# A change to a kernel

A Trainium2 kernel in Tile. Each change is traced through the code before it is run; then its result is given, and at the end why.

## The inputs

From the reference program:

~~~python
kernel_name = 'mk_prb_d1_jaxref_r4_db5d02'
~~~

The reference program's inputs, by name, type and shape:

~~~text
L0_attn_x: float32 [2, 2048, 256]
L0_attn_time_decay: float32 [256]
L0_attn_time_mix_k: float32 [1, 1, 256]
L0_attn_time_mix_v: float32 [1, 1, 256]
L0_attn_time_mix_r: float32 [1, 1, 256]
L0_attn_Wk: float32 [256, 256]
L0_attn_Wv: float32 [256, 256]
L0_attn_Wr: float32 [256, 256]
L0_attn_Wo: float32 [256, 256]
L0_attn_ln_g: float32 [256]
L0_attn_ln_b: float32 [256]
L0_ffn_W1: float32 [8, 256, 1024]
L0_ffn_b1: float32 [8, 1024]
L0_ffn_W2: float32 [8, 1024, 256]
L0_ffn_b2: float32 [8, 256]
L0_ffn_Wr: float32 [256, 8]
L0_ffn_br: float32 [8]
~~~

## The kernel

This version passes the check below. Lines that stand in the diff are not repeated here, as marked.

~~~python
from contextlib import ExitStack
import concourse.bass as bass
import concourse.tile as tile
from concourse import mybir
from concourse.bass import ts
from concourse.masks import make_identity
from concourse._compat import with_exitstack
F32 = mybir.dt.float32
BF16 = mybir.dt.bfloat16
F16 = mybir.dt.float16
I32 = mybir.dt.int32
AF = mybir.ActivationFunctionType
ALU = mybir.AluOpType
AX = mybir.AxisListType
PSUM = bass.MemoryType.PSUM
DRAM = bass.MemoryType.DRAM
SP = mybir.EngineType.SP
LN_EPS = 1e-5
DEN_EPS = 1e-8
FLT_MAX = 3.4028234663852886e38
@with_exitstack
def rwkv_moe_block(
    ctx: ExitStack,
    tc: tile.TileContext,
    x: bass.AP,
    time_decay: bass.AP,
    time_mix_k: bass.AP,
    time_mix_v: bass.AP,
    time_mix_r: bass.AP,
    wkT: bass.AP,
    wvT: bass.AP,
    wrT: bass.AP,
    woT: bass.AP,
    ln_g: bass.AP,
    ln_b: bass.AP,
    w1: bass.AP,
    b1: bass.AP,
    w2: bass.AP,
    b2: bass.AP,
    w_router: bass.AP,
    b_router: bass.AP,
    out: bass.AP,
):
    nc = tc.nc
    P = 128
    B, T, C = x.shape
    E, _, H = w1.shape
    K = 2
    NC = C // P
    NH = H // P
    TB = 512
    NS = TB // P
    NTOK = B * T
    NB = NTOK // TB
    BPS = T // TB
    NT = NTOK // P
    NU = K * NT + E - 1
    NSING = E + 1
    NPAIR = (NU - NSING) // 2
    assert 2 * NPAIR + NSING == NU
    NW = NPAIR + NSING
# ... lines 62 to 77 stand in the diff
    ps_t = ctx.enter_context(tc.tile_pool(name="ps_t", bufs=2, space=PSUM))
    table = dram.tile([NTOK, ROW], F32, name="table")
# ... lines 80 to 88 stand in the diff
    def load_x(b):
        t = rpool.tile([P, NS, C], F32, tag="x", bufs=NB - 1, name=f"x_{b}")
        if b:
            nc.sync.dma_start(t, x_t[:, ts(b, NS), :])
        else:
            for i in range(NS):
                nc.sync.dma_start(t[:, i, :], x_t[:, i, :])
        xts.append(t)
    load_x(0)
    NV = 6
    n_rows = E * NH + NV * NC
    rows = rpool.tile([n_rows, P], F32, bufs=1, name="rows")
    vectors = (
        time_decay,
        time_mix_k.rearrange("a b c -> (a b c)"),
        time_mix_v.rearrange("a b c -> (a b c)"),
        time_mix_r.rearrange("a b c -> (a b c)"),
        ln_g,
        ln_b,
    )
    nc.sync.dma_start(rows[0 : E * NH, :], b1.rearrange("e (c p) -> (e c) p", p=P))
# ... lines 110 to 123 stand in the diff
    wk_sb, wv_sb, wrr_sb, wo_sb = attn_w
    ident = const.tile([P, P], F32, name="ident")
    make_identity(nc, ident)
    upper = const.tile([P, P], BF16, name="upper")
    nc.gpsimd.memset(upper, 1.0)
    nc.gpsimd.affine_select(
        out=upper, in_=upper, compare_op=ALU.is_gt, fill=0.0, base=0,
        pattern=[[1, P]], channel_multiplier=-1,
    )
    power = rout.tile([P, HT], F32, name="power")
# ... lines 134 to 140 stand in the diff
    nc.vector.memset(ones, 1.0)
    restart = rout.tile([P, E, NT], F32, name="restart")
    nc.vector.memset(restart, 1.0)
    nc.vector.memset(restart[:, :, 0:1], 0.0)
    restart3 = rout.tile([P, 3, E], F32, name="restart3")
    nc.vector.memset(restart3, 1.0)
    nc.vector.memset(restart3[:, :, 0:1], 0.0)
    def count(nm, n, dtype=F32, base=0, step=1, chan=0, pool=rout):
        t = pool.tile([P, n], dtype, name=nm)
        nc.gpsimd.iota(
            t, [[step, n]], base=base, channel_multiplier=chan,
            allow_small_or_imprecise_dtypes=True,
        )
# ... lines 154 to 162 stand in the diff
    lo_iota, hi_iota = ramp("lo_iota", P), ramp("hi_iota", NU)
    e_iota = count("e_iota", E)
    k_iota = count("k_iota", KMAX)
    s_iota = count("s_iota", NSING, base=NSING - 1, step=-1)
    u_iota = count("u_iota", NSING, base=2 * NPAIR)
    token = count("token", NT, F32, base=-NTOK // 2, step=P, chan=1)
    rest_row = rout.tile([P, NU], F32, name="rest_row")
    nc.gpsimd.iota(
        rest_row[:, 0 : NU - 1].rearrange("p (a b) -> p a b", b=2), [[0, NU // 2], [P, 2]],
        base=NTOK, channel_multiplier=1, allow_small_or_imprecise_dtypes=True,
    )
    nc.gpsimd.iota(
        rest_row[:, NU - 1 : NU], [[0, 1]], base=NTOK, channel_multiplier=1,
        allow_small_or_imprecise_dtypes=True,
    )
    less = rout.tile([P, NU], F32, name="less")
    nc.gpsimd.tensor_scalar(less, rest_row, float(-NTOK // 2), 0.0, ALU.add, ALU.add)
# ... lines 180 to 222 stand in the diff
                nc.scalar.activation(x2[:, t, :], xt[:, t, :], AF.Identity, bias=m, scale=r)
        nc.sync.dma_start(table_t[:, ts(b, NS), 0:C], x2)
    x2Ts = [None] * NB
# ... lines 226 to 233 stand in the diff
            nc.gpsimd.tensor_copy(xaT[:, :, 0:1], xaTs[b - 1][:, :, TB : TB + 1])
        for c in range(NC):
            tp = ps_t.tile([P, TB], F32, tag="pt", name=f"tp_{b}_{c}")
            for t in range(NS):
                nc.tensor.transpose(tp[:, ts(t, P)], x2[:, t, ts(c, P)], ident)
            nc.scalar.copy(x2T[:, c, :], tp)
            nc.scalar.activation(
                xaT[:, c, 1 : TB + 1], tp, AF.Identity, bias=vec(5, c), scale=vec(4, c)
# ... lines 242 to 290 stand in the diff
    def be(ap):
# ... lines 292 to 321 stand in the diff
    nc.vector.tensor_copy(cols, colp)
    b1cols = dram.tile([E, P, NH], F32, name="b1cols")
# ... lines 324 to 375 stand in the diff
    )
# ... lines 377 to 394 stand in the diff
    nc.tensor.matmul(pre[:, 1, :], ones, hot_flat, start=True, stop=True)
    diff = rt("diff", (P, NT))
    nc.gpsimd.tensor_tensor(diff, m2, m1, ALU.subtract)
    e2 = rt("e2", (P, NT))
# ... lines 399 to 404 stand in the diff
    nc.vector.tensor_tensor_scan(
        cum_flat, restart.rearrange("p e t -> p (e t)"), pre[:, 1, :], 0.0, ALU.mult, ALU.add
    )
    ni = rt("ni", (P, 3, E), I32)
    nc.vector.tensor_copy(ni[:, 0, :], cum[:, :, NT - 1])
    rank = rt("rank", (P, E, NT))
    rank_flat = rank.rearrange("p e t -> p (e t)")
    nc.vector.tensor_tensor(rank_flat, cum_flat, pre[:, 1, :], ALU.subtract)
    nc.vector.tensor_scalar(ni[:, 1, :], ni[:, 0, :], 8, None, ALU.logical_shift_right)
    nc.vector.tensor_scalar(ni[:, 2, :], ni[:, 0, :], 2 * P - 1, None, ALU.bitwise_and)
    nc.vector.tensor_tensor(rank_flat, rank_flat, pre[:, 0, :], ALU.add)
    fhs = rt("fhs", (P, 3, E))
    rem = rt("rem", (P, E))
    nc.vector.tensor_copy(fhs[:, 0, :], ni[:, 1, :])
    nc.vector.tensor_copy(rem, ni[:, 2, :])
    g1 = rt("g1", (P, NT))
    nc.vector.reciprocal(g1, tot)
    nc.vector.tensor_scalar(fhs[:, 1, :], rem, float(P + 1), None, ALU.is_ge)
    nc.vector.scalar_tensor_tensor(
        fhs[:, 2, :], rem, 1.0, fhs[:, 1, :], ALU.is_ge, ALU.subtract
    )
    fcum = rt("fcum", (P, 3, E))
    nc.vector.tensor_tensor_scan(
        fcum.rearrange("p a e -> p (a e)"), restart3.rearrange("p a e -> p (a e)"),
        fhs.rearrange("p a e -> p (a e)"), 0.0, ALU.mult, ALU.add,
    )
    fbef = rt("fbef", (P, 3, E))
    nc.vector.tensor_tensor(fbef, fcum, fhs, ALU.subtract)
    full = fcum[:, 0, E - 1 : E]
    base_h = rt("base_h", (P, E))
    nc.vector.tensor_scalar(base_h, fbef[:, 1, :], full, float(2 * P), ALU.add, ALU.mult)
    base_s = rt("base_s", (P, E))
    nc.vector.tensor_scalar(
        base_s, fbef[:, 2, :], float(-P), float(P * (NU - 1)), ALU.mult, ALU.add
    )
    base_f = rt("base_f", (P, E))
    nc.vector.tensor_scalar(base_f, fbef[:, 0, :], float(2 * P), None, ALU.mult)
    thr = rt("thr", (P, E))
    nc.vector.tensor_scalar(thr, fhs[:, 0, :], float(2 * P), None, ALU.mult)
    nc.vector.tensor_tensor(base_h, base_h, base_s, ALU.subtract)
    nc.vector.tensor_tensor(base_h, base_h, fhs[:, 1, :], ALU.mult)
    nc.vector.tensor_tensor(base_h, base_h, base_s, ALU.add)
    delta = rt("delta", (P, E))
    nc.vector.scalar_tensor_tensor(
        delta, fcum[:, 0, :], float(-2 * P), base_h, ALU.mult, ALU.add
    )
    pos = rt("pos", (P, E, NT))
    nc.vector.tensor_tensor(pos, rank, be(thr), ALU.is_ge)
# ... lines 453 to 459 stand in the diff
    nc.gpsimd.tensor_tensor(r1, hot1, bt(g1), ALU.mult)
    nc.gpsimd.tensor_tensor(r2, hot2, bt(g2), ALU.mult)
    rw = rt("rw", (P, NT, 2 * E))
    nc.gpsimd.tensor_tensor(rw[:, :, 0:E], r2, r1, ALU.add)
    nc.gpsimd.tensor_copy(rw[:, :, E : 2 * E], bt(sd2))
    nc.sync.dma_start(table_t[:, :, C:ROW], rw)
    posk = rt("posk", (P, K, NT))
    for k, h in enumerate((hot1, hot2)):
        at = rt(f"at{k}", tag=("score", "rest")[k])
        nc.vector.tensor_tensor(at, pos.rearrange("p e t -> p t e"), h, ALU.mult)
        nc.vector.tensor_reduce(posk[:, k, :], at, AX.X, ALU.add)
    posi = rt("posi", (P, K * NT), I32)
    nc.vector.tensor_copy(posi, posk.rearrange("p k t -> p (k t)"))
    half = rt("half", (P, 2, K * NT), I32)
    nc.vector.tensor_scalar(half[:, 0, :], posi, P - 1, None, ALU.bitwise_and)
    nc.vector.tensor_scalar(half[:, 1, :], posi, 7, None, ALU.logical_shift_right)
    lohi = rt("lohi", (P, 2, K * NT), F16)
    nc.vector.tensor_copy(lohi, half)
    lo, hi = lohi[:, 0, :], lohi[:, 1, :]
    whose_i = const.tile([P, NW], I32, name="whose_i")
    mine = const.tile([P, NW, E], F32, name="mine")
    def holds(nm, places, limits):
        n, k = places.shape[1], limits.shape[1]
        c = rt(f"{nm}_c", (P, n, k))
        nc.vector.tensor_tensor(
            c, places.unsqueeze(2).to_broadcast([P, n, k]),
            limits.unsqueeze(1).to_broadcast([P, n, k]), ALU.is_ge,
        )
        r = rt(f"{nm}_r", (P, n))
        nc.vector.tensor_reduce(r, c, AX.X, ALU.add)
        return r
    def experts_of_places():
        limits = rt("limits", (P, 2, E))
        nc.vector.tensor_copy(limits[:, 0, :], fcum[:, 0, :])
        nc.vector.tensor_scalar(limits[:, 1, :], fcum[:, 1, :], full, None, ALU.add)
        by_pair = holds("by_pair", k_iota, limits.rearrange("p a e -> p (a e)"))
        by_single = holds("by_single", s_iota, fcum[:, 2, :])
        after = rt("after", (P, KMAX))
        nc.vector.tensor_scalar(after, k_iota, full, float(-E), ALU.is_ge, ALU.mult)
        nc.vector.tensor_tensor(by_pair, by_pair, after, ALU.add)
        whose = rt("whose", (P, NW))
        nc.vector.tensor_copy(whose[:, 0:NPAIR], by_pair[:, 0:NPAIR])
        split = rt("split", (P, NSING))
        used = rt("used", (P, 1))
        nc.vector.tensor_scalar(used, limits[:, 1, E - 1 : E], 2.0, None, ALU.mult)
        nc.vector.tensor_scalar(split, u_iota, used, None, ALU.is_lt)
        n = KMAX - NPAIR
        part = rt("part", (P, 2 * n))
        nc.vector.tensor_copy(
            part.rearrange("p (a b) -> p a b", b=2),
            by_pair[:, NPAIR:KMAX].unsqueeze(2).to_broadcast([P, n, 2]),
        )
        part = part[:, 0:NSING]
        nc.vector.tensor_tensor(part, part, by_single, ALU.subtract)
        nc.vector.tensor_tensor(part, part, split, ALU.mult)
        nc.vector.tensor_tensor(whose[:, NPAIR:NW], part, by_single, ALU.add)
        nc.vector.tensor_scalar_min(whose, whose, float(E - 1))
        nc.vector.tensor_copy(whose_i, whose)
        nc.vector.tensor_tensor(
            mine, whose.unsqueeze(2).to_broadcast([P, NW, E]),
            e_iota.unsqueeze(1).to_broadcast([P, NW, E]), ALU.is_equal,
        )
# ... lines 522 to 555 stand in the diff
    nc.vector.tensor_tensor(empty, invs[:, 0, :], less, ALU.mult)
    row = rt("row", (P, NU))
    nc.vector.tensor_tensor(row, invs[:, 1, :], empty, ALU.subtract)
    into = const.tile([P, NU], I32, name="into")
# ... lines 560 to 582 stand in the diff
        if o == 0:
            zs[b] = a1.tile([P, NC, TB], F32, tag="z", name=f"z_{b}")
        d, n = before[o]
        er = kvr[b][:, 2, o, :]
        dn = a1.tile([P, TB], F32, tag="dn", name=f"dn_{b}_{o}")
        nc.vector.tensor_scalar(dn, d, DEN_EPS, None, ALU.add)
        nc.vector.scalar_tensor_tensor(dn, er, 1.0, dn, ALU.add, ALU.mult)
        nc.vector.reciprocal(dn, dn)
        nc.vector.tensor_tensor(zs[b][:, o, :], n, dn, ALU.mult)
    def attended(b):
        z = zs[b]
        o_sb = a1.tile([P, NS, C], F32, tag="o_sb", name=f"o_sb_{b}")
        for t in range(NS):
            op = ps_a.tile([P, C], F32, tag="pa", name=f"op_{b}_{t}")
            for c in range(NC):
                nc.tensor.matmul(
                    op, z[:, c, ts(t, P)], wo_sb[:, c, :], start=(c == 0), stop=(c == NC - 1)
                )
            nc.scalar.copy(o_sb[:, t, :], op)
        return o_sb
    seq = []
    for i in range(NSING):
        seq += [NPAIR - 1 - i, NPAIR + i]
    SW = len(seq)
    seq += list(range(NPAIR - NSING - 1, -1, -1))
    assert len(seq) == NW and seq[SW] < NFULL
# ... lines 609 to 631 stand in the diff
        rows_of[s] = []
        for i, u in enumerate(units(seq[s])):
            g = gpool.tile([P, ROW], F32, tag=f"xg{i}", name=f"xg_{s}_{i}")
            nc.gpsimd.indirect_dma_start(
                out=g, out_offset=None, in_=table,
                in_offset=bass.IndirectOffsetOnAxis(ap=frm[:, u : u + 1], axis=0),
                bounds_check=NTOK - 1,
            )
            rows_of[s].append(g)
    def unnorm(s):
        if s >= NW:
            return
        gates[s] = []
        for i, g in enumerate(rows_of[s]):
            nc.vector.tensor_scalar(
                g[:, 0:C], g[:, 0:C], g[:, C + E : C + E + 1], None, ALU.mult
            )
        for i, g in enumerate(rows_of[s]):
            gm = small.tile([P, E], F32, tag=f"gm{i}", name=f"gm_{s}_{i}")
            nc.vector.tensor_tensor(gm, g[:, C : C + E], mine[:, seq[s], :], ALU.mult)
            gate = small.tile([P, 1], F32, tag=f"gate{i}", bufs=3, name=f"gate_{s}_{i}")
            nc.vector.tensor_reduce(gate, gm, AX.X, ALU.add)
            gates[s].append(gate)
    def turn(s):
        if s >= NW:
            return
        n = len(rows_of[s]) * P
        xp = ps_t.tile([P, NC, n], F32, tag="pt", name=f"xp_{s}")
        for i, g in enumerate(rows_of[s]):
            for c in range(NC):
                nc.tensor.transpose(xp[:, c, ts(i, P)], g[:, ts(c, P)], ident)
# ... lines 663 to 669 stand in the diff
        for j in range(NH):
            hp = ps_h.tile([P, n], F32, tag="ph", name=f"hp_{s}_{j}")
            for c in range(NC):
                nc.tensor.matmul(
                    hp, w1_sb[:, c, ts(j, P)], xT[:, c, :], start=(c == 0), stop=(c == NC - 1)
                )
            h = hpool.tile([P, 2 * P], F32, tag="h", name=f"h_{s}_{j}")
            nc.scalar.activation(h[:, 0:n], hp, AF.Relu, bias=b1_sb[:, j : j + 1])
# ... lines 678 to 684 stand in the diff
            nc.tensor.matmul(
                yp, hs[j][:, ts(i, P)], w2_sb[:, j, :], start=(j == 0), stop=(j == NH - 1)
            )
        y = gpool.tile([P, C], F32, tag="y", bufs=5, name=f"y_{s}_{i}")
        nc.vector.tensor_tensor(y, yp, b2_sb, ALU.add)
        nc.vector.tensor_scalar(y, y, gates[s][i], None, ALU.mult)
        to, last = (acc, NTOK + 2 * P - 1) if s < SW else (out_rows, NTOK - 1)
        return nc.gpsimd.indirect_dma_start(
            out=to, out_offset=bass.IndirectOffsetOnAxis(ap=into[:, u : u + 1], axis=0),
            in_=y, in_offset=None, bounds_check=last, compute_op=ALU.add,
# ... lines 695 to 709 stand in the diff
        if o == 0 and 1 <= b <= NB:
            o_sb = attended(b - 1)
            nc.gpsimd.dma_start(acc_t[:, ts(b - 1, NS), :], o_sb, accum_op=ALU.add)
        if b < NB:
            scans(b, o)
# ... lines 715 to 725 stand in the diff
                adds[1].ins, adds[0].ins.name,
# ... lines 727 to 738 stand in the diff
_INS = [
    _P + "x", _P + "time_decay", _P + "time_mix_k", _P + "time_mix_v", _P + "time_mix_r",
    _P + "Wk", _P + "Wv", _P + "Wr", _P + "Wo", _P + "ln_g", _P + "ln_b",
    _F + "W1", _F + "b1", _F + "W2", _F + "b2", _F + "Wr", _F + "br",
]
_TRANSPOSED = {_P + "Wk", _P + "Wv", _P + "Wr", _P + "Wo"}
def kernel(**inputs):
    import numpy as _np
    import concourse.bacc as _bacc
    import concourse.tile as _tile
    from concourse import mybir as _mybir
    from concourse.bass_utils import run_bass_kernel_spmd as _run
    nc = _bacc.Bacc("TRN2", target_bir_lowering=False, num_devices=1)
    arrays, args = {}, []
    for name in _INS:
        a = _np.asarray(inputs[name])
        a = _np.ascontiguousarray(a.T if name in _TRANSPOSED else a)
        arrays[f"in_{name}_dram"] = a
        args.append(
            nc.dram_tensor(
                f"in_{name}_dram", a.shape, _mybir.dt.from_np(a.dtype), kind="ExternalInput"
            ).ap()
        )
    shape = _np.asarray(inputs[_P + "x"]).shape
    o = nc.dram_tensor("out_0_dram", shape, _mybir.dt.float32, kind="ExternalOutput").ap()
    with _tile.TileContext(nc) as tc:
        rwkv_moe_block(tc, *args, o)
    r = _run(nc, [arrays], core_ids=[0])
    return r.results[0]["out_0_dram"]
~~~

## The check

Each version is built for the chip and then run in the instruction-level simulator with its race detector on. The run must end, and the outputs must be finite and agree with the reference within bounds. A version can fail by a data race, a semaphore race, a deadlock, NaN or inf, wrong values, a read of memory that it has not written, or a refusal by the build. The simulator fills memory that was never written with NaN and refuses most reads of bytes that still belong to an earlier tile. Tile gives a tile its slot at its first write; tiles of one tag take their slots in the order in which the code first writes them, while other ready work may be reordered; a deadlock over slots is found when the kernel is built.

## Change 1, to the kernel above

~~~diff
--- before.py
+++ after.py
@@ -62,16 +62,15 @@
     KMAX = (NU + 1) // 2
     NFULL = -((E * (2 * P - 1) - K * NTOK) // (2 * P))
     ROW = C + 2 * E
-    HEAD = 3
     HT = NT // 2
+    EW = 32
     x_rows = x.rearrange("b t d -> (b t) d")
     x_t = x.rearrange("b (n p) d -> p (b n) d", p=P)
     out_rows = out.rearrange("b t d -> (b t) d")
     const = ctx.enter_context(tc.tile_pool(name="const", bufs=1))
     dram = ctx.enter_context(tc.tile_pool(name="dram", bufs=1, space=DRAM))
     small = ctx.enter_context(tc.tile_pool(name="small", bufs=2))
-    kvr_pool = ctx.enter_context(tc.tile_pool(name="kvr", bufs=HEAD))
-    mixes = ctx.enter_context(tc.tile_pool(name="mixes", bufs=3))
+    kvr_pool = ctx.enter_context(tc.tile_pool(name="kvr", bufs=NB // 2))
     ps_h = ctx.enter_context(tc.tile_pool(name="ps_h", bufs=2, space=PSUM))
     ps_y = ctx.enter_context(tc.tile_pool(name="ps_y", bufs=2, space=PSUM))
     ps_a = ctx.enter_context(tc.tile_pool(name="ps_a", bufs=2, space=PSUM))
@@ -80,9 +79,11 @@
     acc = dram.tile([NTOK + 2 * P, C], F32, name="acc")
     table_t = table.rearrange("(n p) r -> p n r", p=P)
     acc_t = acc[0:NTOK, :].rearrange("(n p) d -> p n d", p=P)
+    projecting = ctx.enter_context(ExitStack())
+    mixes = projecting.enter_context(tc.tile_pool(name="mixes", bufs=6))
     routing = ctx.enter_context(ExitStack())
+    xa_pool = routing.enter_context(tc.tile_pool(name="xa", bufs=1))
     rout = routing.enter_context(tc.tile_pool(name="rout", bufs=1))
-    hmix = routing.enter_context(tc.tile_pool(name="hmix", bufs=6))
     fronts = routing.enter_context(ExitStack())
     rpool = fronts.enter_context(tc.tile_pool(name="rpool", bufs=2, side="right"))
     xts = []
@@ -110,14 +111,15 @@
     for i, v in enumerate(vectors):
         r0 = E * NH + i * NC
         nc.sync.dma_start(rows[r0 : r0 + NC, :], v.rearrange("(c p) -> c p", p=P))
-    wr_sb = const.tile([P, NC, E], F32, name="wr_sb")
-    nc.sync.dma_start(wr_sb, w_router.rearrange("(c p) e -> p c e", p=P))
+    wr_sb = const.tile([P, NC, EW], F32, name="wr_sb")
+    nc.gpsimd.memset(wr_sb, 0.0)
+    nc.sync.dma_start(wr_sb[:, :, 0:E], w_router.rearrange("(c p) e -> p c e", p=P))
     br_bc = const.tile([P, E], F32, name="br_bc")
     nc.sync.dma_start(br_bc, b_router.rearrange("(a e) -> a e", a=1).to_broadcast([P, E]))
-    for b in range(1, NB):
-        load_x(b)
     attn_w = []
-    for nm, src in (("wk", wkT), ("wv", wvT), ("wr", wrT), ("wo", woT)):
+    for b, (nm, src) in zip((4, 5, 6, NB), (("wk", wkT), ("wv", wvT), ("wr", wrT), ("wo", woT))):
+        while len(xts) < b:
+            load_x(len(xts))
         t = const.tile([P, NC, C], F32, name=nm)
         nc.sync.dma_start(t, src.rearrange("(c p) o -> p c o", p=P))
         attn_w.append(t)
@@ -134,7 +136,7 @@
     nc.vector.memset(power, -0.5)
     rr_all = rout.tile([P, NT], F32, name="rr_all")
     ve_all = rout.tile([P, NT], F32, name="ve_all")
-    prio = rout.tile([P, HT, E], F32, name="prio")
+    prio = rout.tile([P, NT, E], F32, name="prio")
     for e in range(E):
         nc.vector.memset(prio[:, :, e : e + 1], float(E - e))
     ones = const.tile([P, P], BF16, name="ones")
@@ -154,9 +156,9 @@
         return t
     CH = 8
     def ramp(nm, n):
-        t = rout.tile([P, n, CH], F16, name=nm)
+        t = rout.tile([P, n, 2], F16, name=nm)
         nc.gpsimd.iota(
-            t, [[1, n], [0, CH]], base=0, channel_multiplier=0,
+            t, [[1, n], [0, 2]], base=0, channel_multiplier=0,
             allow_small_or_imprecise_dtypes=True,
         )
         return t
@@ -180,43 +182,39 @@
     zero = rpool.tile([P, C], F32, bufs=1, name="zero")
     nc.gpsimd.memset(zero, 0.0)
     sd2 = const.tile([P, NT], F32, name="sd2")
-    sps = [ps_y.tile([P, HT, E], F32, tag="py", name=f"sp{h}") for h in range(2)]
-    kvr = [None] * NB
+    sps = [ps_y.tile([P, HT, EW], F32, tag="py", name=f"sp{h}") for h in range(2)]
     rrs, mrrs, xaTs = [None] * NB, [None] * NB, [None] * NB
-    def stats(blocks):
-        n = len(blocks) * NS
-        b0 = blocks[0]
+    def stats(b):
         def mk(nm, shape):
-            return rpool.tile(shape, F32, bufs=1, name=f"{nm}_{b0}")
-        st = mk("st", [P, n, 6])
-        mv = mk("mv", [P, n, 2])
-        for i in range(n):
-            nc.vector.bn_stats(st[:, i, :], xts[b0 + i // NS][:, i % NS, :])
+            return rpool.tile(shape, F32, bufs=1, name=f"{nm}_{b}")
+        st = mk("st", [P, NS, 6])
+        mv = mk("mv", [P, NS, 2])
+        for i in range(NS):
+            nc.vector.bn_stats(st[:, i, :], xts[b][:, i, :])
             nc.vector.bn_aggr(mv[:, i, :], st[:, i, :])
         mean, var = mv[:, :, 0], mv[:, :, 1]
-        at = slice(b0 * NS, b0 * NS + n)
-        w = mk("w", [P, n])
+        at = ts(b, NS)
+        w = mk("w", [P, NS])
         nc.gpsimd.tensor_scalar(w, var, 1.0 + LN_EPS, LN_EPS * LN_EPS, ALU.mult, ALU.add)
-        rr = rr_all[:, at]
-        nc.gpsimd.tensor_tensor(rr, w, power[:, 0:n], ALU.pow)
+        rrs[b] = rr_all[:, at]
+        nc.gpsimd.tensor_tensor(rrs[b], w, power[:, 0:NS], ALU.pow)
         nc.gpsimd.tensor_scalar(ve_all[:, at], var, LN_EPS, 0.0, ALU.add, ALU.add)
-        mrr = mk("mrr", [P, n])
-        nc.vector.scalar_tensor_tensor(mrr, mean, -1.0, rr, ALU.mult, ALU.mult)
-        for i, b in enumerate(blocks):
-            rrs[b], mrrs[b] = rr[:, ts(i, NS)], mrr[:, ts(i, NS)]
+        mrrs[b] = (mean, mk("mrr", [P, NS]))
     def divisors(half):
         at = slice(half * HT, (half + 1) * HT)
-        rs = rt(f"rs{half}", (P, HT))
-        nc.gpsimd.tensor_tensor(rs, ve_all[:, at], power, ALU.pow)
-        inv_rr = rt(f"inv_rr{half}", (P, HT))
-        nc.vector.reciprocal(inv_rr, rr_all[:, at])
-        nc.vector.tensor_tensor(sd2[:, at], rs, inv_rr, ALU.mult)
+        nc.gpsimd.tensor_tensor(rs[:, at], ve_all[:, at], power, ALU.pow)
+    def undivided():
+        inv_rr = rt("inv_rr", (P, NT))
+        nc.vector.reciprocal(inv_rr, rr_all)
+        nc.vector.tensor_tensor(sd2, rs, inv_rr, ALU.mult)
     x2s = [None] * NB
     def normed(b):
         xt = xts[b]
+        mean, mrr = mrrs[b]
+        nc.vector.scalar_tensor_tensor(mrr, mean, -1.0, rrs[b], ALU.mult, ALU.mult)
         x2 = x2s[b] = rpool.tile([P, NS, C], F32, tag="x2", bufs=3, name=f"x2_{b}")
         for t in range(NS):
-            r, m = rrs[b][:, t : t + 1], mrrs[b][:, t : t + 1]
+            r, m = rrs[b][:, t : t + 1], mrr[:, t : t + 1]
             if t:
                 nc.vector.tensor_scalar(x2[:, t, :], xt[:, t, :], r, m, ALU.mult, ALU.add)
             else:
@@ -226,8 +224,7 @@
     def turned(b):
         x2 = x2s[b]
         x2T = x2Ts[b] = rpool.tile([P, NC, TB], F32, tag="x2T", name=f"x2T_{b}")
-        home = rpool if b < HEAD else const
-        xaT = xaTs[b] = home.tile([P, NC, TB + 1], F32, bufs=1, name=f"xaT_{b}")
+        xaT = xaTs[b] = xa_pool.tile([P, NC, TB + 1], F32, name=f"xaT_{b}")
         if b % BPS == 0:
             nc.gpsimd.memset(xaT[:, :, 0:1], 0.0)
         else:
@@ -242,49 +239,66 @@
             )
     s8s = [None] * NB
     def scored(b):
-        p8 = ps_a.tile([E, TB], F32, tag="pa", name=f"p8_{b}")
+        p8 = ps_a.tile([P, P], F32, tag="pa", name=f"p8_{b}")
         for c in range(NC):
-            nc.tensor.matmul(
-                p8, wr_sb[:, c, :], x2Ts[b][:, c, :], start=(c == 0), stop=(c == NC - 1)
-            )
-        s8s[b] = rpool.tile([E, TB], F32, tag="s8", name=f"s8_{b}")
+            for t in range(NS):
+                nc.tensor.matmul(
+                    p8[t * EW : (t + 1) * EW, :], wr_sb[:, c, :], x2Ts[b][:, c, ts(t, P)],
+                    start=(c == 0), stop=(c == NC - 1), skip_group_check=True,
+                    tile_position=(0, t * EW),
+                )
+        s8s[b] = rpool.tile([P, P], F32, tag="s8", name=f"s8_{b}")
         nc.scalar.copy(s8s[b], p8)
     def routed(b):
-        for t in range(NS):
-            i = b * NS + t
-            nc.tensor.transpose(sps[i // HT][:, i % HT, :], s8s[b][:, ts(t, P)], ident[:E, :E])
-    head_mixes = []
-    def blend(b):
-        now, last = xaTs[b][:, :, 1 : TB + 1], xaTs[b][:, :, 0:TB]
-        dx = mixes.tile([P, NC, TB], F32, tag="dx", bufs=1, name=f"dx_{b}")
-        nc.vector.tensor_tensor(dx, now, last, ALU.subtract)
-        ms = []
-        for i in range(3):
-            pool = hmix if b < HEAD and len(head_mixes) % 9 < 6 else mixes
-            head_mixes.append(0)
-            m = pool.tile([P, NC, TB], F32, tag="mix", name=f"mix{i}_{b}")
-            for c in range(NC):
-                nc.vector.scalar_tensor_tensor(
-                    m[:, c, :], dx[:, c, :], vec(1 + i, c), last[:, c, :], ALU.mult, ALU.add
-                )
-            ms.append(m)
-            yield ms
-        return
-    def project(b, ms, i, o):
-        if kvr[b] is None:
-            kvr[b] = kvr_pool.tile([P, 3, NC, TB], F32, tag="kvr", name=f"kvr_{b}")
-        w, f, sign = ((wk_sb, AF.Exp, 1.0), (wv_sb, AF.Copy, 1.0), (wrr_sb, AF.Exp, -1.0))[i]
-        p = ps_a.tile([P, TB], F32, tag="pa", name=f"p{i}_{b}_{o}")
-        for c in range(NC):
-            nc.tensor.matmul(
-                p, w[:, c, ts(o, P)], ms[i][:, c, :], start=(c == 0), stop=(c == NC - 1)
-            )
-        nc.scalar.activation(kvr[b][:, i, o, :], p, f, scale=sign)
+        i = b * NS % HT
+        sp = sps[b * NS // HT][:, i : i + NS, :]
+        nc.tensor.transpose(sp.rearrange("p t e -> p (t e)"), s8s[b], ident)
+    blends = [[] for _ in range(NB)]
+    def blender():
+        for b in range(NB):
+            now, last = xaTs[b][:, :, 1 : TB + 1], xaTs[b][:, :, 0:TB]
+            dx = mixes.tile([P, NC, TB], F32, tag="dx", bufs=1, name=f"dx_{b}")
+            nc.vector.tensor_tensor(dx, now, last, ALU.subtract)
+            for i in range(3):
+                m = mixes.tile([P, NC, TB], F32, tag="mix", name=f"mix{i}_{b}")
+                for c in range(NC):
+                    nc.vector.scalar_tensor_tensor(
+                        m[:, c, :], dx[:, c, :], vec(1 + i, c), last[:, c, :],
+                        ALU.mult, ALU.add,
+                    )
+                blends[b].append(m)
+                yield
+    blending = blender()
+    def mix(n):
+        for _ in range(n):
+            next(blending)
+    kvr = [None] * NB
+    def pieces():
+        for b in range(NB):
+            pool = kvr_pool if b < NB // 2 else kvr_late
+            kvr[b] = pool.tile([P, 3, NC, TB], F32, tag="kvr", name=f"kvr_{b}")
+            for i, (w, f, sign) in enumerate(
+                ((wk_sb, AF.Exp, 1.0), (wv_sb, AF.Copy, 1.0), (wrr_sb, AF.Exp, -1.0))
+            ):
+                for o in range(NC):
+                    m = blends[b][i]
+                    p = ps_a.tile([P, TB], F32, tag="pa", name=f"p{i}_{b}_{o}")
+                    for c in range(NC):
+                        nc.tensor.matmul(
+                            p, w[:, c, ts(o, P)], m[:, c, :], start=(c == 0), stop=(c == NC - 1)
+                        )
+                    nc.scalar.activation(kvr[b][:, i, o, :], p, f, scale=sign)
+                    yield
+    projected = pieces()
+    def some(n):
+        for _ in range(n):
+            next(projected)
     def rt(nm, shape=(P, NT, E), dtype=F32, tag=None):
         return rout.tile(list(shape), dtype, tag=tag or nm, name=nm)
-    score, rest, cand = rt("score"), rt("rest"), rt("cand", (P, HT, E))
+    rs = rt("rs", (P, NT))
+    score, rest, cand = rt("score"), rt("rest"), rt("cand")
     hot1, hot2 = rt("hot1"), rt("hot2")
-    m1, m2, top = rt("m1", (P, NT)), rt("m2", (P, NT)), rt("top", (P, HT))
+    m1, m2, top = rt("m1", (P, NT)), rt("m2", (P, NT)), rt("top", (P, NT))
     hot = rt("hot", (P, E, NT), BF16)
     def bt(ap, n=NT):
         return ap.unsqueeze(2).to_broadcast([P, n, E])
@@ -292,30 +306,30 @@
         return ap.unsqueeze(2).to_broadcast([P, E, NT])
     def first_best(s, m, h):
         nc.vector.tensor_reduce(m, s, AX.X, ALU.max)
-        nc.vector.tensor_tensor(cand, s, bt(m, HT), ALU.is_equal)
+        nc.vector.tensor_tensor(cand, s, bt(m), ALU.is_equal)
         nc.vector.tensor_tensor(cand, cand, prio, ALU.mult)
         nc.vector.tensor_reduce(top, cand, AX.X, ALU.max)
-        nc.vector.tensor_tensor(h, cand, bt(top, HT), ALU.is_equal)
-    def best_two(half):
-        t = slice(half * HT, (half + 1) * HT)
-        s = score[:, t, :]
-        nc.vector.tensor_tensor(s, sps[half], bt(sd2[:, t], HT), ALU.mult)
+        nc.vector.tensor_tensor(h, cand, bt(top), ALU.is_equal)
+    def best_two():
+        for half in range(2):
+            t = slice(half * HT, (half + 1) * HT)
+            nc.vector.tensor_tensor(
+                score[:, t, :], sps[half][:, :, 0:E], bt(sd2[:, t], HT), ALU.mult
+            )
         nc.vector.tensor_tensor(
-            s, s, br_bc.unsqueeze(1).to_broadcast([P, HT, E]), ALU.add
-        )
-        nc.vector.tensor_scalar_max(s, s, 0.0)
-        first_best(s, m1[:, t], hot1[:, t, :])
+            score, score, br_bc.unsqueeze(1).to_broadcast([P, NT, E]), ALU.add
+        )
+        nc.vector.tensor_scalar_max(score, score, 0.0)
+        first_best(score, m1, hot1)
         flat = "p t e -> p (t e)"
         nc.vector.scalar_tensor_tensor(
-            rest[:, t, :].rearrange(flat), hot1[:, t, :].rearrange(flat), -FLT_MAX,
-            s.rearrange(flat), ALU.mult, ALU.add,
-        )
-        first_best(rest[:, t, :], m2[:, t], hot2[:, t, :])
-        nc.vector.tensor_tensor(
-            hot[:, :, t].rearrange("p e t -> p t e"), hot1[:, t, :], hot2[:, t, :], ALU.add
-        )
+            rest.rearrange(flat), hot1.rearrange(flat), -FLT_MAX, score.rearrange(flat),
+            ALU.mult, ALU.add,
+        )
+        first_best(rest, m2, hot2)
+        nc.vector.tensor_tensor(hot.rearrange("p e t -> p t e"), hot1, hot2, ALU.add)
     order = ctx.enter_context(tc.manual_schedule())
-    stats([0])
+    stats(0)
     colp = ps_t.tile([P, n_rows], F32, tag="pt", name="colp")
     nc.tensor.transpose(colp, rows, ident[:n_rows, :n_rows])
     cols = const.tile([P, n_rows], F32, name="cols")
@@ -324,52 +338,62 @@
     def vec(i, c):
         j = E * NH + i * NC + c
         return cols[:, j : j + 1]
+    td = const.tile([P, NC], F32, name="td")
+    stats(1)
     normed(0)
-    stats([1])
     turned(0)
+    stats(2)
     normed(1)
-    stats([2, 3])
     scored(0)
     turned(1)
-    td = const.tile([P, NC], F32, name="td")
     nc.scalar.activation(td, cols[:, E * NH : E * NH + NC], AF.Exp)
-    normed(2)
+    stats(3)
+    mix(3)
     routed(0)
     scored(1)
+    normed(2)
+    some(1)
     turned(2)
+    routed(1)
+    stats(4)
     normed(3)
-    stats([4, 5])
-    routed(1)
+    some(2)
     scored(2)
     turned(3)
+    divisors(0)
+    stats(5)
     normed(4)
-    blends = [None] * NB
-    for blends[0] in blend(0):
-        pass
-    normed(5)
-    stats([6, 7])
     routed(2)
+    some(2)
     scored(3)
     turned(4)
-    normed(6)
-    divisors(0)
+    mix(3)
     routed(3)
+    some(1)
+    stats(6)
+    normed(5)
     scored(4)
     turned(5)
-    normed(7)
-    best_two(0)
+    stats(7)
+    normed(6)
     routed(4)
+    some(2)
     scored(5)
     turned(6)
+    divisors(1)
+    normed(7)
     routed(5)
+    some(2)
     scored(6)
     turned(7)
-    divisors(1)
-    for blends[1] in blend(1):
-        pass
+    mix(3)
     routed(6)
+    some(2)
     scored(7)
+    some(1)
     routed(7)
+    undivided()
+    best_two()
     nc.sync.dma_start(
         b1cols.rearrange("e p h -> p e h"),
         cols[:, 0 : E * NH].rearrange("p (e h) -> p e h", e=E),
@@ -377,18 +401,9 @@
     nc.sync.dma_start(acc[0:NTOK, :], x_rows)
     for i in range(2):
         nc.sync.dma_start(acc[NTOK + i * P : NTOK + (i + 1) * P, :], zero)
-    def filler():
-        for b in range(HEAD):
-            for i in range(3):
-                for o in range(NC):
-                    project(b, blends[b], i, o)
-                    yield
-    fill = filler()
-    def some(n):
-        for _ in range(n):
-            next(fill, None)
+    fronts.close()
+    kvr_late = ctx.enter_context(tc.tile_pool(name="kvr_late", bufs=NB // 2, side="right"))
     some(3)
-    best_two(1)
     pre = ps_t.tile([P, 2, E * NT], F32, tag="pt", name="pre")
     hot_flat = hot.rearrange("p e t -> p (e t)")
     nc.tensor.matmul(pre[:, 0, :], upper, hot_flat, start=True, stop=True)
@@ -399,6 +414,7 @@
     nc.scalar.activation(e2, diff, AF.Exp)
     tot = rt("tot", (P, NT))
     nc.gpsimd.tensor_scalar(tot, e2, 1.0, 0.0, ALU.add, ALU.add)
+    mix(3)
     some(2)
     cum = rt("cum", (P, E, NT))
     cum_flat = cum.rearrange("p e t -> p (e t)")
@@ -453,7 +469,8 @@
     nc.vector.tensor_tensor(pos, pos, be(delta), ALU.mult)
     nc.vector.tensor_tensor(pos, pos, rank, ALU.add)
     nc.vector.tensor_tensor(pos, pos, be(base_f), ALU.add)
-    some(4)
+    mix(3)
+    some(9)
     g2 = rt("g2", (P, NT))
     nc.gpsimd.tensor_tensor(g2, e2, g1, ALU.mult)
     r1, r2 = rt("r1", tag="cum"), rt("r2", tag="rank")
@@ -522,34 +539,40 @@
     inv = ps_y.tile([P, 2 * NU], F32, tag="py", name="inv")
     opool = routing.enter_context(tc.tile_pool(name="opool", bufs=2))
     for i0 in range(0, K * NT, CH):
-        a = opool.tile([P, P, CH], F16, tag="oh_a", name=f"oh_a_{i0}")
-        cols_of = lo[:, i0 : i0 + CH].unsqueeze(1)
-        nc.vector.tensor_tensor(a, lo_iota, cols_of.to_broadcast([P, P, CH]), ALU.is_equal)
-        bq = opool.tile([P, 2, NU, CH], F16, tag="oh_b", name=f"oh_b_{i0}")
-        cols_of = hi[:, i0 : i0 + CH].unsqueeze(1)
-        nc.vector.tensor_tensor(
-            bq[:, 0], hi_iota, cols_of.to_broadcast([P, NU, CH]), ALU.is_equal
-        )
+        tables = []
+        for nm, n, src, ramp2 in (("a", P, lo, lo_iota), ("b", NU, hi, hi_iota)):
+            t = opool.tile([P, CH // 2, n, 2], F16, tag=f"oh_{nm}", name=f"oh_{nm}_{i0}")
+            nc.vector.tensor_tensor(
+                t,
+                ramp2.unsqueeze(1).to_broadcast([P, CH // 2, n, 2]),
+                src[:, i0 : i0 + CH].rearrange("p (a b) -> p a b", b=2).unsqueeze(2)
+                .to_broadcast([P, CH // 2, n, 2]),
+                ALU.is_equal,
+            )
+            tables.append(t)
+        a, bq = tables
+        bt_ = opool.tile([P, CH // 2, NU, 2], F16, tag="oh_t", name=f"oh_t_{i0}")
         for i in range(CH):
             t = (i0 + i) % NT
-            nc.scalar.activation(
-                bq[:, 1, :, i], bq[:, 0, :, i], AF.Copy, scale=token[:, t : t + 1]
-            )
-        if i0 == CH:
-            for blends[2] in blend(2):
-                pass
-        if i0 == 4 * CH:
+            at = (slice(None), i // 2, slice(None), i % 2)
+            nc.scalar.activation(bt_[at], bq[at], AF.Copy, scale=token[:, t : t + 1])
+        if i0 // CH == 3:
+            mix(3)
+        elif i0 // CH == 5:
             experts_of_places()
-        if i0 // CH in (3, 6):
-            some(1)
+            mix(3)
+            some(6)
+        elif i0 // CH == 6:
+            some(3)
+        elif i0 // CH == 7:
+            mix(1)
         for i in range(CH):
-            nc.tensor.matmul(
-                inv.rearrange("p (a u) -> p a u", a=2), a[:, :, i], bq[:, :, :, i],
-                start=(i0 + i == 0), stop=(i0 + i == K * NT - 1),
-            )
-    fronts.close()
-    gpool = ctx.enter_context(tc.tile_pool(name="gpool", bufs=3, side="right"))
-    wpool = ctx.enter_context(tc.tile_pool(name="wpool", bufs=3, side="right"))
+            for j, right in enumerate((bq, bt_)):
+                nc.tensor.matmul(
+                    inv[:, j * NU : (j + 1) * NU], a[:, i // 2, :, i % 2],
+                    right[:, i // 2, :, i % 2],
+                    start=(i0 + i == 0 and j == 0), stop=(i0 + i == K * NT - 1 and j == 1),
+                )
     invs = rt("invs", (P, 2, NU))
     nc.vector.tensor_copy(invs, inv.rearrange("p (a u) -> p a u", a=2))
     empty = rt("empty", (P, NU))
@@ -560,23 +583,26 @@
     nc.vector.tensor_tensor(into, row, rest_row, ALU.add)
     frm = const.tile([P, NU], I32, name="frm")
     nc.vector.tensor_scalar_min(frm, into, float(NTOK - 1))
-    some(7)
+    mix(2)
     routing.close()
-    a1 = ctx.enter_context(tc.tile_pool(name="a1", bufs=1))
-    a2 = ctx.enter_context(tc.tile_pool(name="a2", bufs=2))
-    hpool = ctx.enter_context(tc.tile_pool(name="hpool", bufs=2 * NH))
+    gpool = ctx.enter_context(tc.tile_pool(name="gpool", bufs=3, side="right"))
+    wpool = ctx.enter_context(tc.tile_pool(name="wpool", bufs=2, side="right"))
     before = {}
     def scans(b, o):
         first = b % BPS == 0
         ek, v = kvr[b][:, 0, o, :], kvr[b][:, 1, o, :]
         decay = td[:, o : o + 1].to_broadcast([P, TB])
-        d = a2.tile([P, TB], F32, tag=f"den{o}", name=f"den_{b}_{o}")
-        n = a2.tile([P, TB], F32, tag=f"num{o}", name=f"num_{b}_{o}")
-        last = [0.0 if first else t[:, TB - 1 : TB] for t in before.get(o, (None, None))]
-        nc.vector.tensor_tensor_scan(d, decay, ek, 0.0 if first else last[0], ALU.mult, ALU.add)
+        last = [0.0, 0.0]
+        if not first:
+            for i, t in enumerate(before[o]):
+                last[i] = small.tile([P, 1], F32, tag=f"last{o}{i}", name=f"last{i}_{b}_{o}")
+                nc.scalar.copy(last[i], t[:, TB - 1 : TB])
+        d = a1.tile([P, TB], F32, tag=f"den{o}", name=f"den_{b}_{o}")
+        n = a1.tile([P, TB], F32, tag=f"num{o}", name=f"num_{b}_{o}")
+        nc.vector.tensor_tensor_scan(d, decay, ek, last[0], ALU.mult, ALU.add)
         kv = a1.tile([P, TB], F32, tag="kv", name=f"kv_{b}_{o}")
         nc.vector.tensor_tensor(kv, ek, v, ALU.mult)
-        nc.vector.tensor_tensor_scan(n, decay, kv, 0.0 if first else last[1], ALU.mult, ALU.add)
+        nc.vector.tensor_tensor_scan(n, decay, kv, last[1], ALU.mult, ALU.add)
         before[o] = (d, n)
     zs = {}
     def gated(b, o):
@@ -609,23 +635,30 @@
     def units(w):
         return [2 * w, 2 * w + 1] if w < NPAIR else [NPAIR + w]
     weights, rows_of, xTs, gates = {}, {}, {}, {}
-    def load_weights(s):
+    def expert_of(s):
+        w = seq[s]
+        return nc.values_load(
+            whose_i[0:1, w : w + 1], engines=[SP], min_val=0, max_val=E - 1,
+            skip_runtime_bounds_check_because="held to the experts by a minimum above",
+        )
+    def load_first(s):
         if s >= NW:
             return
-        w = seq[s]
-        ev = nc.values_load(
-            whose_i[0:1, w : w + 1], engines=[SP], min_val=0, max_val=E - 1,
-            skip_runtime_bounds_check_because="held to the experts by a minimum above",
-        )
-        b1_sb = wpool.tile([P, NH], F32, tag="b1", name=f"b1_{s}")
+        ev = expert_of(s)
+        b1_sb = wpool.tile([P, NH], F32, tag="b1", bufs=3, name=f"b1_{s}")
         nc.sync.dma_start(b1_sb, b1cols[bass.ds(ev, 1)].rearrange("a p h -> p (a h)"))
-        w1_sb = wpool.tile([P, NC, H], F32, tag="w1", name=f"w1_{s}")
+        w1_sb = wpool.tile([P, NC, H], F32, tag="w1", bufs=3, name=f"w1_{s}")
         nc.sync.dma_start(w1_sb, w1[bass.ds(ev, 1)].rearrange("a (c p) h -> p (a c) h", p=P))
+        weights[s, 1] = (w1_sb, b1_sb)
+    def load_second(s):
+        if s >= NW:
+            return
+        ev = expert_of(s)
         b2_sb = wpool.tile([P, C], F32, tag="b2", name=f"b2_{s}")
         nc.sync.dma_start(b2_sb, b2[bass.ds(ev, 1), :].to_broadcast([P, C]))
         w2_sb = wpool.tile([P, NH, C], F32, tag="w2", name=f"w2_{s}")
         nc.sync.dma_start(w2_sb, w2[bass.ds(ev, 1)].rearrange("a (c p) d -> p (a c) d", p=P))
-        weights[s] = (w1_sb, b1_sb, w2_sb, b2_sb)
+        weights[s, 2] = (w2_sb, b2_sb)
     def gather(s):
         if s >= NW:
             return
@@ -663,7 +696,7 @@
         xT = xTs[s] = gpool.tile([P, NC, n], F32, tag="xT", bufs=2, name=f"xT_{s}")
         nc.vector.tensor_copy(xT, xp)
     def first_product(s):
-        w1_sb, b1_sb = weights[s][0:2]
+        w1_sb, b1_sb = weights[s, 1]
         xT = xTs[s]
         n = xT.shape[2]
         hs = []
@@ -678,7 +711,7 @@
             hs.append(h)
         return hs
     def second_product(s, hs, i):
-        w2_sb, b2_sb = weights[s][2:4]
+        w2_sb, b2_sb = weights[s, 2]
         u = units(seq[s])[i]
         yp = ps_y.tile([P, C], F32, tag="py", name=f"yp_{s}_{i}")
         for j in range(NH):
@@ -695,15 +728,21 @@
         )
     gather(0)
     gather(1)
-    load_weights(0)
-    load_weights(1)
+    load_first(0)
+    load_second(0)
+    load_first(1)
+    some(7)
     unnorm(0)
     turn(0)
+    some(2)
     unnorm(1)
-    ahead, last_o = None, None
+    projecting.close()
+    a1 = ctx.enter_context(tc.tile_pool(name="a1", bufs=1))
+    hpool = ctx.enter_context(tc.tile_pool(name="hpool", bufs=2 * NH))
     for s in range(NW):
         if s != SW:
-            load_weights(s + 2)
+            load_second(s + 1)
+            load_first(s + 2)
         gather(s + 2)
         hs = first_product(s)
         b, o = divmod(s, NC)
@@ -715,11 +754,6 @@
         turn(s + 1)
         if b < NB:
             gated(b, o)
-        if o == 1 and ahead is not None:
-            for i in range(3):
-                for oo in range(NC):
-                    project(ahead, blends[ahead], i, oo)
-            ahead = None
         adds = [second_product(s, hs, i) for i in range(len(units(seq[s])))]
         if len(adds) == 2:
             tc.declare_no_dep(
@@ -727,12 +761,9 @@
                 reason="a pair's two units hold different tokens",
             )
         unnorm(s + 2)
-        if o == 0 and HEAD <= b + 2 < NB:
-            ahead = b + 2
-            for blends[ahead] in blend(ahead):
-                pass
         if s == SW - 1:
-            load_weights(s + 3)
+            load_second(s + 2)
+            load_first(s + 3)
             nc.sync.dma_start(out_rows, acc[0:NTOK, :])
 _P = "L0_attn_"
 _F = "L0_ffn_"
~~~

### Trace

1. The diff in order.
 - Head: `EW = 32` is added and `HEAD` goes. `kvr_pool` gets `bufs=NB // 2`, `mixes` becomes a 6-slot pool under `projecting`, and `xa_pool` is new.
 - Loads: `wr_sb` is padded to 32 columns, and the x loads interleave with the four weight loads.
 - Routing set-up: `prio`, `ramp`, `sps`, `stats`, `divisors`/`undivided` and `normed` change shape or grouping.
 - `turned`, `scored` and `routed`: xaT comes from `xa_pool`; scores go through four column tiles of one PSUM tile, then one transpose.
 - `blender`/`mix(n)` and `pieces`/`some(n)` replace `blend`, `project` and `filler`.
 - `first_best` and `best_two` work on all NT columns.
 - The hand schedule of `mix`, `some`, `stats` and the rest is rewritten.
 - `fronts.close()` moves up, and `kvr_late` opens on the right.
 - The one-hot loop is repacked, with two matmuls per column into `inv`.
 - Scans copy the carry into `last`; den and num become single-buffered.
 - Weight loads split into `load_first`/`load_second`; the main loop loses its `ahead` projections.

2. Sizes. The schedule names blocks 0 to 7, so NB=8, NTOK=4096, NT=32 and HT=16. `xp` is `[P, NC, 256]` F32 in a 2 KiB bank, so NC is at most 2. The old filler issued 3+2+4+1+1+7=18 pieces for HEAD*3*NC, which gives NC=2. With E=8, NU=71, NSING=9, NPAIR=31, NW=40 and SW=18.

3. `wr_sb`: is the padding defined? `nc.gpsimd.memset(wr_sb, 0.0)` covers all 32 columns, and the DMA then overwrites 0:E. Both write columns 0:E of one tile, so Tile orders them. Defined.

4. `scored`: four accumulation groups are open at once in one bank. Group t writes partitions 32t to 32t+31. The Trainium skill's PSUM page says a first matmul clears bits in its bank only on the quadrants it writes, and that groups in different quadrants are independent. All use row position 0, and the PSUM tile's column position matches t*32. The four starts at c=0 do not disturb one another.

5. `routed`: the transpose of `[128,128]` yields tokens on partitions and 4*32 columns. Its target `sps[b*NS//HT][:, i:i+4, :]` is 128 columns of a 16*32*4=2048-byte tile, exactly one bank. `best_two` reads `[:, :, 0:E]` of each half after `routed(7)`. That agrees.

6. `divisors` writes `rs[:, 0:16]` after `stats(3)` and `rs[:, 16:32]` after `stats(7)`. `undivided` reads `rs` and `rr_all` after both. `mrrs[b]` holds (mean, tile), and `normed` writes the tile before reading it. Every `stats(b)` precedes `normed(b)`.

7. `inv`: only the first matmul with j=0 starts; it clears the bank's bits on all quadrants, so j=1's first write to columns 71 to 141 finds clear bits and overwrites. Later matmuls add. The one-hot indices `i // 2, :, i % 2` match the table built from `(a b)` with b=2.

8. Weight loads. At s=0 `load_second(1)` and `load_first(2)` are issued. At s=17, w2 for 18 and w1 for 19, then at the end w2 for 19 and w1 for 20. At s=18 the pair is skipped; s=19 starts with 20 and 21. Every set is loaded before use, and w2 for 19 takes the slot of 17, whose products are already issued.

9. Carry: `nc.scalar.copy(last[i], t[:, TB-1:TB])` precedes the new d and n in the single slot, and `before[o]` still names the old tile. The old readers are `gated` of the previous block, also issued earlier. It closes.

10. `mix`: 3+3+3 in the front, then 3, 3, 3 (trip 3), 3 (trip 5), 1 (trip 7), 2. That is 24 = 8*3, all the mixes.

11. `some`: does it produce all pieces? `pieces` yields after each, so the total needed is NB*3*NC=48. Front: 1+2+2+1+2+2+2+1=13. After `fronts.close()`: 3 makes 16, the kept `some(2)` makes 18, `some(9)` makes 27. One-hot loop: trip 5 gives `some(6)`, 33; trip 6 gives `some(3)`, 36. Then `some(7)` gives 43 and `some(2)` gives 45. The hidden ranges around these calls are covered by diff hunks, and the main loop as printed has no `some`. Three pieces are never issued.

12. Which three? Pieces 42 to 47 belong to block 7, in order i=0 (o=0,1), i=1 (o=0,1), i=2 (o=0,1). Issued: 42, 43, 44. Missing: v for o=1 and the receptance for o=0 and o=1. So `kvr[7][:, 1, 1, :]` and `kvr[7][:, 2, 0:2, :]` have no writer anywhere. The only write is `nc.scalar.activation(kvr[b][:, i, o, :], p, f, scale=sign)`.

13. Are they read? At s=14, `divmod(14, 2)` is (7, 0). `scans(7, 0)` reads i=0 and i=1 of o=0, both written. `gated(7, 0)` takes `er = kvr[b][:, 2, o, :]` and feeds it to `scalar_tensor_tensor(dn, er, 1.0, dn, ...)`: 512 columns never written under this tile. At s=15, `scans(7, 1)` also reads the missing v. `kvr_late` opens on the right side after `fronts.close()`, so the bytes are either never-written NaN or leftovers of rpool tiles. Either way the tile's own data are absent.

14. Do slots stall earlier? Mix 18 to 20 (trip 5) take the slots of mixes 12 to 14, read by pieces 24 to 29. Before that `mix(3)` only 27 pieces, 0 to 26, are issued; 27 to 29 come in the `some(6)` right after. So the Vector writes of mixes 19 and 20 wait on TensorE matmuls later in the text. Is that a cycle? Pieces 27 to 29 need mixes 13 and 14, already written, ps_a slots and a ScalarE copy; on TensorE they follow trip 4's matmuls, whose tables precede mix 19 on Vector. Nothing they need lies behind mix 19 on VectorE, so no cycle follows, unless the manual schedule demands one global order, which the printed lines do not show.

15. Do pieces ever outrun mixes? Piece p reads mix p//2: 13 pieces need mix 6 with 9 made, 27 need 13 with 15 made, 36 need 17 with 22 made, 45 need 22 with 24 made. No index error.

16. Weighing. The three missing projections hold on every schedule, and `gated(7, 0)` meets the first of them. A slot deadlock at trip 5 is possible but not supported by the dependencies. A NaN downstream would only follow if the unwritten read itself went unrefused. The forecast is a read of unwritten or stale bytes in `kvr[7]`.

Verdict before the run: it reads memory that it has not written, or goes out of bounds (chance of passing: 3 in 100).

### Result

The version read memory that it had not written, or went out of bounds.

~~~text
RuntimeError: Attempt to read data for sbuf tensor kvr_7_1294 (id: 234) accessed memory that's potentially conflicting with
  - x_1_110 (line 91, id: 10)
~~~

## Trying a fix

Steps 11 to 13 found it: 45 of 48 pieces issue, so part of `kvr_7_1294` (id 234) has no writer. The bytes read still belong to `x_1_110` (line 91, id 10), of `rpool`. Three pieces before trip 5's `mix(3)` also clear step 14's slot wait.

~~~diff
--- before.py
+++ after.py
@@ -559,4 +559,6 @@
         if i0 // CH == 3:
             mix(3)
+        elif i0 // CH == 4:
+            some(3)
         elif i0 // CH == 5:
             experts_of_places()
~~~

The running count becomes 27, 30, 36, 39, 46, 48, so all of `kvr[7]` is written before `projecting.close()`. Pieces never outrun mixes: 30 need mix 14 of 18 made, 39 need 19 of 21, 46 need 22 of 24. Mixes 18 to 20 now reuse slots whose readers are already issued. No tile grows. The remaining risk is a later fault, in the second half of the main loop, that the refused read hid. Chance of passing: 90 in 100.

The patched version passed the check.

The pass confirms that three more pieces before `projecting.close()` suffice; the patched version was not run on a chip. The patch cures the fault: every slice of `kvr[7]` gets a writer. It gives up no part of the change, though three projections now stand ahead of trip 4's matmuls in the code. That the slot wait of step 14 needed clearing is not shown, since the failing version was built with it.

## Why change 1 failed

The rule comes from the code: `pieces()` issues one projection per `next`, and nothing outside the hand-placed calls of `some` drains it. Before the change, `some` covered only the first `HEAD` blocks, and the nested `project(ahead, ...)` loops covered every kind and column of the rest. The first unwritten read in code order is `er` in `gated(7, 0)`, likely the refused one, though the message names no reading line. On a chip the gate would use leftover bytes and give wrong outputs for block 7. That follows from the code and was not run.

The trace in hindsight. Steps 11 to 13 decided it: the sum of the calls, the missing slices and the first reader. The recount agrees, and the patched version passed with the sum completed.

Step 15 is false in "36 need 17 with 22 made": `some(3)` stands in trip 6 and `mix(1)` in trip 7, so 21 mixes were made by then. Its conclusion still holds, since mix 17 existed.

Step 14 left the manual schedule open. The message is a refused read in the simulator, so the build had ended, which rules out a slot deadlock in the failing version. It also settles step 13's choice between NaN and leftovers: the bytes still belonged to an x tile.

To carry over. When work is issued by generators through hand-placed calls such as `some(n)`, add up every call against the generator's full length and name any piece left over with its reader. Repeat the sum whenever the schedule is redistributed.
